# A change to a kernel

A Trainium2 kernel in raw Bass. Each change is traced through the code before it is run; then its result is given, and at the end why.

## The inputs

From the reference program:

~~~python
kernel_name = 'mk_decoder_postln_d1_seqx_r8_88a288'
~~~

The reference program's inputs, by name, type and shape:

~~~text
x: float32 [32, 64, 128]
ctx_1024: float32 [32, 64, 128]
mask_BxS2_fk1: float32 [32, 64]
L0_attn_W_aiv: float32 [128, 3072]
L0_attn_decay_bias: float32 [1024]
L0_attn_W_mix: float32 [1024, 128]
L0_attn_b_mix: float32 [128]
L0_xattn_Wp: float32 [128, 128]
L0_xattn_bp: float32 [128]
L0_ffn_routing_W: float32 [8, 128]
L0_ffn_expert_bias: float32 [8]
L0_ffn_sW1: float32 [128, 64]
L0_ffn_sb1: float32 [64]
L0_ffn_sW2: float32 [64, 128]
L0_ffn_sb2: float32 [128]
L0_ffn_rW1: float32 [8, 128, 64]
L0_ffn_rb1: float32 [8, 64]
L0_ffn_rW2: float32 [8, 64, 128]
L0_ffn_rb2: float32 [8, 128]
~~~

## The kernel

This version passes the check below. Parts that the changes do not touch are left out, as marked.

~~~python
import concourse.bass as bass
from concourse import mybir
from contextlib import ExitStack
def decoder_layer(nc, x, ctx_in, mask, w_aiv, decay_bias, w_mix, b_mix, wp, bp, routing_w,
                  expert_bias, s_w1, s_b1, s_w2, s_b2, r_w1, r_b1, r_w2, r_b2, out):
    F32, BF16, U32 = mybir.dt.float32, mybir.dt.bfloat16, mybir.dt.uint32
    ALU, ACT, AXX = mybir.AluOpType, mybir.ActivationFunctionType, mybir.AxisListType.X
    B, S, D = x.shape
    P = 128
    SEQ_T = P // S
    TILES = B * S // P
    TG = 4
    GROUPS = TILES // TG
    TOK = TG * P
    SEQ_G = TG * SEQ_T
    REC = w_mix.shape[0]
    CT = REC // P
    PAD = S + 1
    LEN = SEQ_G * PAD
    NH = 16
    DK = D // NH
    HH = NH // 2
    PAIRS = HH // 2
    UNITS = 2 * TG
    VC = DK + 1
    E, HID = r_b1.shape
    MT = E * HID // P
    EPS, TINY, CLAMP = 1e-5, 1e-10, 1e-4
    GSTART = 1.0 / TINY
    NEG = -1e9
    with ExitStack() as stack:
        def sb(name, shape, dt=F32):
            return stack.enter_context(nc.sbuf_tensor(name, shape, dt))
        def sem(name):
            return stack.enter_context(nc.semaphore(name))
# ... lines 36 to 47 left out
        NV = CT + MT + 1 + TILES
        R_B1, R_MASK = CT, CT + MT + 1
        vec_rows = sb("vec_rows", [NV, P])
        vec = sb("vec", [P, NV])
# ... lines 52 to 77 left out
        PB = 4
# ... lines 79 to 86 left out
        r2 = sb("r2", [P, TG, D])
        x2 = sb("x2", [P, TG, D])
# ... lines 89 to 98 left out
        r3 = sb("r3", [P, TG, D])
        y_out = r3
        norm_sb = {n: (sb(f"st{n}", [P, TG, 6]), sb(f"mv{n}", [P, TG, 2]),
                       sb(f"ln{n}", [P, TG]), sb(f"rstd{n}", [P, TG])) for n in (1, 2, 3)}
        bank = [stack.enter_context(nc.psum_tensor(f"bank{n}", [P, 512], F32)) for n in range(8)]
        ZA, ZI, ZV, SC, TR, PV, CB, MX = bank
        x_in = [sem(f"x_in{g}") for g in range(GROUPS)]
        ctx_in_s = [sem(f"ctx_in{g}") for g in range(GROUPS)]
        key_in = sem("key_in")
        waiv_in = [sem(f"waiv_in{n}") for n in range(4)]
        small_in = sem("small_in")
        w_in = sem("w_in")
        out_done = sem("out_done")
        ident_made = sem("ident_made")
        const_made = sem("const_made")
        pool_step = sem("pool_step")
        dve_const = sem("dve_const")
        prep_tr = sem("prep_tr")
        prep_copied = sem("prep_copied")
        xb_made = sem("xb_made")
# ... lines 119 to 126 left out
        dev_made = {n: sem(f"dev_made{n}") for n in (1, 2, 3)}
        rstd_made = {n: sem(f"rstd_made{n}") for n in (1, 2, 3)}
        xn_made = {n: sem(f"xn_made{n}") for n in (1, 2, 3)}
# ... lines 130 to 140 left out
        route_step = sem("route_step")
        sp_made, act_made, cf_made = sem("sp_made"), sem("act_made"), sem("cf_made")
        cfT_ready, cfT_made = sem("cfT_ready"), sem("cfT_made")
        cb_ready, hid_ready, silu_made, hw_made = sem("cb_ready"), sem("hid_ready"), sem("silu_made"), sem("hw_made")
        y_ready = sem("y_ready")
        w_in_act = sem("w_in_act")
        kb_made = sem("kb_made")
        pick_step = sem("pick_step")
        eps_col = sb("eps_col", [P, 1])
        PREP = ["vec", "mask", "x0", "wp", "rw", "bias"] + [f"x{g}" for g in range(1, GROUPS)] + \
               [f"c{g}" for g in range(GROUPS)]
        prep_at = lambda name: PREP.index(name) + 1
        prep_bank = lambda n: (SC, MX, TR, PV)[n % 4]
        PREP_BIAS, PREP_ALL = prep_at("bias"), len(PREP)
        PREP_X = [prep_at(f"x{g}") for g in range(GROUPS)]
        EARLY = prep_at("x0")
        SMALL = 12
        DVE_CONSTS = 13
        ROUTE = 5
        PICK = 6
        seqs = lambda buf, ct: buf[:, ct, :].rearrange("p (s k) -> p s k", k=PAD)[:, :, 1:PAD]
        flat = lambda ap: ap.rearrange("p t d -> p (t d)")
        toks = lambda ap: ap.rearrange("p (s k) -> p s k", k=S)
        tile = lambda ap, t: ap[:, t * P:(t + 1) * P]
        def head_start(engine, *sems):
            for s in sems:
                engine.sem_inc(s, 1)
        def groups(body, engine):
            body(0, None, None)
            body(1, 0, None)
            with engine.Fori(2, GROUPS) as i:
                body(i, i - 1, i - 2)
            body(None, GROUPS - 1, GROUPS - 2)
            body(None, None, GROUPS - 1)
        first = lambda g: isinstance(g, int) and g == 0
        block = stack.enter_context(nc.Block())
        @block.sync
        def _(sp):
            sp.sem_inc(out_done, 16)
            tok = lambda a: a.rearrange("(t b) s d -> (b s) t d", b=SEQ_T)
            w3 = w_aiv.rearrange("d (p c) -> d p c", p=3)
            sp.dma_start(x_nat[:, 0:TG, :], tok(x)[:, 0:TG, :]).then_inc(x_in[0], 16)
            for n in range(4):
                cols = slice(n * REC // 4, (n + 1) * REC // 4)
                sp.dma_start(waiv_sb[:, :, cols], w3[:, :, cols]).then_inc(waiv_in[n], 16)
            for g in range(1, GROUPS):
                ts = slice(g * TG, (g + 1) * TG)
                sp.dma_start(x_nat[:, ts, :], tok(x)[:, ts, :]).then_inc(x_in[g], 16)
            for g in range(GROUPS):
                ts = slice(g * TG, (g + 1) * TG)
                sp.dma_start(ctx_nat[:, ts, :], tok(ctx_in)[:, ts, :]).then_inc(ctx_in_s[g], 16)
            for half in range(2):
                sp.dma_start(ctx_key[half * S:(half + 1) * S, :, :],
                             ctx_in.rearrange("b s d -> s b d")).then_inc(key_in, 16)
            sp.dma_start(w1_sb[:, 0:E * HID].rearrange("d (e h) -> d e h", e=E),
                         r_w1.rearrange("e d h -> d e h")).then_inc(w_in, 16)
            sp.dma_start(w1_sb[:, E * HID:], s_w1).then_inc(w_in, 16)
            sp.dma_start(w2_sb[:, 0:MT, :], r_w2.rearrange("(m e) h d -> (e h) m d", e=2)).then_inc(w_in, 16)
            sp.dma_start(w2_sb[0:HID, MT, :], s_w2).then_inc(w_in, 16)
            sp.wait_ge(dve_const, 4)
            sp.dma_start(b2_sb[0:E, :], r_b2).then_inc(w_in, 16)
            sp.dma_start(b2_sb[E:E + 1, :], s_b2.rearrange("(a d) -> a d", a=1)).then_inc(w_in, 16)
            out_t = out.rearrange("(t b) s d -> (b s) t d", b=SEQ_T)
            with sp.Fori(0, GROUPS) as g:
                sp.wait_ge(xn_made[3], g * TG + TG + 1)
                sp.dma_start(out_t[:, bass.ds(g * TG, TG), :], y_out[:, :, :]).then_inc(out_done, 16)
            sp.wait_ge(out_done, 16 * GROUPS + 16)
        @block.gpsimd
        def _(pool):
            head_start(pool, v2_made)
            steps = [0]
            def step(ins):
                steps[0] += 1
                ins.then_inc(pool_step, 1)
                pool.wait_ge(pool_step, steps[0])
            step(nc.gpsimd.memset(ident[:, :], 0.0))
            nc.gpsimd.affine_select(out=ident[:, :], in_=ident[:, :], compare_op=ALU.not_equal, fill=1.0, base=0,
# ... lines 218 to 226 left out
            nc.gpsimd.affine_select(out=sel[:, :, :].rearrange("e m (b h) -> e m b h", b=2),
                                    in_=sel[:, :, :].rearrange("e m (b h) -> e m b h", b=2),
                                    compare_op=ALU.not_equal, fill=1.0, base=0,
                                    pattern=[[-2, MT], [-1, 2], [0, HID]], channel_multiplier=1).then_inc(const_made, 1)
            step(nc.gpsimd.memset(ind[:, :], 0.0))
            nc.gpsimd.affine_select(out=ind[:, :].rearrange("b (c q) -> b c q", c=SEQ_T),
                                    in_=ind[:, :].rearrange("b (c q) -> b c q", c=SEQ_T),
                                    compare_op=ALU.not_equal, fill=1.0, base=0,
                                    pattern=[[-1, SEQ_T], [0, S]], channel_multiplier=1).then_inc(const_made, 1)
            nc.gpsimd.iota(iota_i[:, :], pattern=[[0, TG], [1, E]], base=0, channel_multiplier=0).then_inc(const_made, 1)
            for n in range(TG):
                step(nc.gpsimd.memset(v2[n][:, :, :, :], 0.0))
                step(nc.gpsimd.memset(v2[n][0:S, :, :, DK:VC], 1.0))
                step(nc.gpsimd.memset(v2[n][S:P, :, :, VC + DK:2 * VC], 1.0))
            def square(g, ct):
                pool.wait_ge(a_clamped, g * CT + ct + 1)
                if not first(g):
                    pool.wait_ge(h_made, (g - 1) * CT + ct + 1)
                nc.gpsimd.tensor_tensor(seqs(q_buf, ct), seqs(a_buf, ct), seqs(a_buf, ct), ALU.mult).then_inc(a2_made, 1)
            def keys(g, t):
                if not (first(g) and t < 2):
                    pool.wait_ge(score_ready, g * UNITS + 2 * (t - 1) + 1)
                nc.gpsimd.tensor_tensor(kexp[t % 2][:, :, :],
                                        cT[:, bass.ds(g * TG + t, 1), :].to_broadcast([P, HH, P]),
                                        kmask[:, :, None].to_broadcast([P, HH, P]), ALU.mult).then_inc(kexp_made, 1)
            def values2(g, t):
                if not first(g):
                    pool.wait_ge(pv_ready, (g - 1) * UNITS + 2 * t + 2 + 1)
                pool.wait_ge(kexp_made, g * TG + t + 1)
                for half in range(2):
                    rows = slice(half * S, (half + 1) * S)
                    seq = bass.ds((g * TG + t) * SEQ_T, SEQ_T)
                    src = ctx_key[rows, seq, :].rearrange("k b (n h d) -> k b n h d", h=2, d=DK)[:, :, :, half, :]
                    nc.gpsimd.tensor_tensor(v2[t][rows, :, :, half * VC:half * VC + DK], src,
                                            mask_key[rows, seq][:, :, None, None].to_broadcast([S, SEQ_T, HH, DK]),
                                            ALU.mult).then_inc(v2_made, 1)
                    pool.wait_ge(v2_made, 2 * (g * TG + t) + half + 1 + 1)
            def iteration(gA, gB, gC):
                A, Bs = gA is not None, gB is not None
                for q in range(TG):
# ... lines 267 to 272 left out
                if first(gA):
                    for g in range(GROUPS):
                        pool.wait_ge(prep_copied, PREP_BIAS)
                        pool.wait_ge(prep_copied, PREP_X[g])
                        xg = x_nat[:, g * TG:(g + 1) * TG, :]
                        nc.gpsimd.tensor_tensor(xg, xg, bias_bc[:, None, 0:D].to_broadcast([P, TG, D]),
                                                ALU.add).then_inc(xb_made, 1)
                    pool.wait_ge(prep_copied, PREP_ALL)
                    pool.wait_ge(key_in, 32)
                if A:
                    for t in range(2):
                        keys(gA, t)
                        values2(gA, t)
            groups(iteration, pool)
        @block.tensor
        def _(pe):
            def prep(n):
                name, to = PREP[n], prep_bank(n)
                if n >= 4:
                    pe.wait_ge(prep_copied, n - 3)
                if name == "vec":
                    pe.wait_ge(small_in, 16 * SMALL)
                    pe.wait_ge(dve_const, 1)
                    last = nc.tensor.transpose(to[:, 0:NV], vec_rows[:, :], ident[0:NV, 0:NV])
                elif name == "mask":
                    last = nc.tensor.transpose(to[:, 0:B], mask_rows[:, :, :].rearrange("b c s -> b (c s)"), ident[0:B, 0:B])
                elif name == "wp":
                    last = nc.tensor.transpose(to[:, 0:D], wp_nat[:, :], ident[:, :])
                elif name == "rw":
                    last = nc.tensor.transpose(to[:, 0:E], rw_nat[:, :], ident[0:E, 0:E])
                elif name == "bias":
                    pe.wait_ge(dve_const, 7)
                    last = nc.tensor.matmul(to[:, 0:2 * D + E], ones_row[:, :], row_bias[:, :], start=True, stop=True)
                else:
                    src, came = (x_nat, x_in) if name[0] == "x" else (ctx_nat, ctx_in_s)
                    g = int(name[1:])
                    pe.wait_ge(came[g], 16)
                    for t in range(TG):
                        last = nc.tensor.transpose(tile(to, t), src[:, g * TG + t, :], ident[:, :])
                last.then_inc(prep_tr, 1)
            def project(g, ct):
                if first(g):
                    pe.wait_ge(waiv_in[ct // 2], 16)
                for p, (z, ready) in enumerate(((ZA, za_ready), (ZI, zi_ready), (ZV, zv_ready))):
                    if not (first(g) and ct == 0):
                        pe.wait_ge((a_made, i_made, iv_made)[p], g * CT + ct)
                    nc.tensor.matmul(z[:, :], waiv_sb[:, p, ct * P:(ct + 1) * P], xT[:, bass.ds(g * TOK, TOK)],
                                     start=True, stop=True).then_inc(ready, 1)
            def mix(gA, gC, ct):
                if ct == 0:
                    if first(gA):
                        pe.wait_ge(w_in_act, 16)
                    else:
                        pe.wait_ge(res_made[1], gA)
                    if gC is not None:
                        pe.wait_ge(hw_made, gC * MT + MT + 1)
                pe.wait_ge(h_made, gA * CT + ct + 1)
                states = h_buf[:, ct, :].rearrange("p (s k) -> p s k", k=PAD)[:, :, 1:PAD]
                last = nc.tensor.matmul(CB[:, :], wmix_sb[:, ct, :], states, start=(ct == 0), stop=(ct == CT - 1))
                if ct == CT - 1:
                    last.then_inc(mix_ready, 1)
# ... lines 334 to 338 left out
            def scores(g, u):
                t, half = divmod(u, 2)
                if u == 0:
                    pe.wait_ge(x1T_made, g + 1)
                if half == 0:
                    pe.wait_ge(kexp_made, g * TG + t + 1)
                if u:
                    pe.wait_ge(shifted, g * UNITS + u)
                elif not first(g):
                    pe.wait_ge(res_made[2], g)
                pe.nop(nofuse=True)
                nc.tensor.matmul(SC[:, :], ind[:, :],
                                 key_bias[:, bass.ds(g * TG + t, 1), :].to_broadcast([P, HH, S]),
                                 start=True, stop=False, skip_group_check=True)
                rows = slice(half * S, (half + 1) * S)
                for b in range(SEQ_T):
                    last = nc.tensor.matmul(SC[b * S:(b + 1) * S, :], x1T[rows, t * P + b * S:t * P + (b + 1) * S],
                                            kexp[t % 2][rows, :, b * S:(b + 1) * S],
                                            start=False, stop=True, skip_group_check=True)
                last.then_inc(score_ready, 1)
            def turn_probs(g, u):
                pe.wait_ge(exp_made, g * UNITS + u + 1)
                pe.wait_ge(pT_made, g * UNITS + u + 1)
                for p in range(PAIRS):
                    last = nc.tensor.transpose(tile(TR, p), tile(prob[u % PB], p), ident[:, :])
                last.then_inc(pT_ready, 1)
            def values(g, u):
                t, half = divmod(u, 2)
                pe.wait_ge(pT_made, g * UNITS + u + 1 + 1)
                if half == 0:
                    pe.wait_ge(v2_made, 2 * (g * TG + t + 1) + 1)
                    pe.wait_ge(attn_made, g * TG + t + 1)
                for p in range(PAIRS):
                    pair = half * PAIRS + p
                    for b in range(SEQ_T):
                        last = nc.tensor.matmul(PV[b * S:(b + 1) * S, pair * 2 * VC:(pair + 1) * 2 * VC],
                                                probT[u % 2][:, p * P + b * S:p * P + (b + 1) * S],
                                                v2[t][:, b, pair, :], start=True, stop=True)
                last.then_inc(pv_ready, 1)
# ... lines 378 to 381 left out
            def turn_attn(g):
                pe.wait_ge(attn_made, g * TG + TG + 1)
                pe.wait_ge(pT_made, g * UNITS + UNITS + 1)
                turn(TR, attn).then_inc(attnT_ready, 1)
# ... lines 386 to 392 left out
            def turn_x2(g):
                pe.wait_ge(xn_made[2], g * TG + TG + 1)
                pe.wait_ge(res_made[3], g + 1)
                turn(MX, x2).then_inc(x2T_ready, 1)
# ... lines 397 to 403 left out
            def hidden(g, m):
                width = P if m < MT else HID
                if m == 1:
                    pe.wait_ge(lg_made, g + 1)
                elif m >= 2:
                    pe.wait_ge(silu_made, g * (MT + 1) + m - 1 + 1)
                nc.tensor.matmul((MX, CB)[m % 2][0:width, :], w1_sb[:, m * P:m * P + width], x2T[:, :],
                                 start=True, stop=True).then_inc(hid_ready, 1)
# ... lines 412 to 417 left out
            def spread_cf(g, m):
                if m == 0:
                    pe.wait_ge(cfT_made, g + 1)
                else:
                    pe.wait_ge(hw_made, g * MT + m + 1)
                nc.tensor.matmul(CB[:, :], sel[:, m, :], cfT[:, :], start=True, stop=True).then_inc(cb_ready, 1)
            def experts_out(g, part):
                if part == 0:
                    pe.wait_ge(silu_made, (g + 1) * (MT + 1) + 1)
                if part >= 2:
                    pe.wait_ge(hw_made, g * MT + part)
                for t in range(TG):
                    if part == 0:
                        lhsT, rhs = tile(cfT, t), b2_sb[:, :]
                    elif part == 1:
                        lhsT, rhs = tile(hs[0:HID, MT, :], t), w2_sb[0:HID, MT, :]
                    else:
                        lhsT, rhs = tile(hw[:, part - 2, :], t), w2_sb[:, part - 2, :]
                    last = nc.tensor.matmul(tile(MX, t), lhsT, rhs, start=(part == 0 and t == 0),
                                            stop=(part == MT + 1), skip_group_check=True)
                if part == MT + 1:
                    last.then_inc(y_ready, 1)
# ... lines 440 to 546 left out
                    out_proj(gB)
                if C:
                    experts_out(gC, 5)
                if A:
                    mix(gA, gC, 1)
                    mix(gA, gC, 2)
                    mix(gA, gC, 3)
                    mix(gA, gC, 4)
                    mix(gA, gC, 5)
            head_start(pe, score_ready, pT_ready, pv_ready, attnT_ready, x1T_ready)
            pe.wait_ge(ident_made, 1)
            pe.wait_ge(small_in, 16 * SMALL)
            for n in range(EARLY):
                prep(n)
            pe.wait_ge(prep_copied, EARLY)
            groups(iteration, pe)
        @block.scalar
        def _(act):
            head_start(act, silu_made, pT_made, dev_made[1], dev_made[2], dev_made[3])
            row = lambda v: v.rearrange("(a n) -> a n", a=1)
            act.wait_ge(dve_const, 2)
            act.dma_start(vec_rows[0:CT, :], decay_bias.rearrange("(c p) -> c p", p=P)).then_inc(small_in, 16)
            act.dma_start(vec_rows[R_B1:R_B1 + MT, :], r_b1.rearrange("(m e) h -> m (e h)", e=2)).then_inc(small_in, 16)
            act.dma_start(vec_rows[R_B1 + MT:R_B1 + MT + 1, 0:HID], row(s_b1)).then_inc(small_in, 16)
            act.dma_start(vec_rows[R_MASK:NV, :], mask.rearrange("(t b) s -> t (b s)", b=SEQ_T)).then_inc(small_in, 16)
            for c in range(SEQ_T):
                act.dma_start(mask_rows[:, c, :], mask).then_inc(small_in, 16)
            act.dma_start(mask_pair[:, :, :], mask.rearrange("(t b) s -> b t s", b=SEQ_T)).then_inc(small_in, 16)
            act.dma_start(row_bias[0:1, 0:D], row(b_mix)).then_inc(small_in, 16)
            act.dma_start(row_bias[0:1, D:2 * D], row(bp)).then_inc(small_in, 16)
            act.dma_start(row_bias[0:1, 2 * D:], row(expert_bias)).then_inc(small_in, 16)
            act.dma_start(wp_nat[:, :], wp).then_inc(small_in, 16)
            act.dma_start(rw_nat[:, :], routing_w).then_inc(small_in, 16)
            act.dma_start(wmix_sb[:, :, :], w_mix.rearrange("(c p) d -> p c d", p=P)).then_inc(w_in_act, 16)
            def prep_copy(n):
                name, src = PREP[n], prep_bank(n)
                dst = {"vec": vec[:, :], "mask": mask_key[:, :], "wp": wpT[:, :], "rw": rwT[:, :], "bias": bias_bc[:, :]}.get(name)
# ... lines 584 to 588 left out
            def gates(g, ct):
                act.wait_ge(za_ready, g * CT + ct + 1)
                if not first(g):
                    act.wait_ge(h_made, (g - 1) * CT + ct + 1)
                nc.scalar.activation(seqs(a_buf, ct), toks(ZA[:, :]), ACT.Sigmoid, bias=vec[:, ct:ct + 1]).then_inc(a_made, 1)
                act.wait_ge(zi_ready, g * CT + ct + 1)
                if not first(g):
                    act.wait_ge(sig_made, (g - 1) * CT + ct + 1)
                nc.scalar.activation(iv_buf[:, ct, :], ZI[:, :], ACT.Sigmoid).then_inc(i_made, 1)
            def gate_sqrt(g, ct):
                act.wait_ge(a2_made, g * CT + ct + 1)
                nc.scalar.activation(seqs(q_buf, ct), seqs(q_buf, ct), ACT.Sqrt, bias=1.0, scale=-1.0).then_inc(s_made, 1)
            def exps(g, u):
                act.wait_ge(shifted, g * UNITS + u + 1)
                nc.scalar.activation(prob[u % PB][:, :], prob[u % PB][:, :], ACT.Exp).then_inc(exp_made, 1)
            def probs_turned(g, u):
                act.wait_ge(pT_ready, g * UNITS + u + 1 + 1)
                act.wait_ge(pv_ready, g * UNITS + max(0, u - 1) + 1)
                nc.scalar.activation(probT[u % 2][:, :], TR[:, :], ACT.Copy).then_inc(pT_made, 1)
            def deviation(n, g):
                act.wait_ge(mv_made[n], g * TG + TG)
                act.wait_ge(rstd_made[n], g + 1)
                nc.scalar.activation(norm_sb[n][2][:, :], norm_sb[n][1][:, :, 1], ACT.Sqrt,
                                     bias=eps_col[:, :]).then_inc(dev_made[n], 1)
            def mix_copied(g):
                act.wait_ge(mix_ready, g + 1)
                act.wait_ge(score_ready, g * UNITS + 1)
                nc.scalar.activation(mixT[:, :], CB[:, :], ACT.Copy).then_inc(mixT_made, 1)
            def x1_copied(g):
                act.wait_ge(x1T_ready, g + 2)
                nc.scalar.activation(x1T[:, :], TR[:, :], ACT.Copy).then_inc(x1T_made, 1)
            def attn_copied(g):
                act.wait_ge(attnT_ready, g + 2)
                nc.scalar.activation(attnT[:, :], TR[:, :], ACT.Copy).then_inc(attnT_made, 1)
            def x2_copied(g):
                act.wait_ge(x2T_ready, g + 1)
                nc.scalar.activation(x2T[:, :], MX[:, :], ACT.Copy).then_inc(x2T_made, 1)
            def route_exp(g):
                act.wait_ge(nabs_made, g + 1)
                nc.scalar.activation(rt[1][:, :, :], rt[0][:, :, :], ACT.Exp).then_inc(expl_made, 1)
            def route_ln(g):
                act.wait_ge(route_step, g * ROUTE + 1)
                nc.scalar.activation(rt[3][:, :, :], rt[2][:, :, :], ACT.Ln).then_inc(ln1p_made, 1)
            def route_sqrt(g):
                act.wait_ge(sp_made, g + 1)
                nc.scalar.activation(rt[9][:, :, :], rt[8][:, :, :], ACT.Sqrt).then_inc(act_made, 1)
            def combine_copied(g):
                act.wait_ge(cfT_ready, g + 1)
                nc.scalar.activation(cfT[0:E + 1, :], CB[0:E + 1, :], ACT.Copy).then_inc(cfT_made, 1)
# ... lines 638 to 716 left out
                    gate_sqrt(gA, 7)
                if first(gA):
                    for n in range(EARLY, len(PREP)):
                        prep_copy(n)
                if Bs:
                    attn_copied(gB)
                    deviation(2, gB)
                if C:
                    deviation(3, gC)
            def silu(g, m):
                width = P if m < MT else HID
                act.wait_ge(hid_ready, g * (MT + 1) + m + 1)
                nc.scalar.activation(hs[0:width, m, :], (MX, CB)[m % 2][0:width, :], ACT.Silu,
                                     bias=vec[0:width, R_B1 + m:R_B1 + m + 1]).then_inc(silu_made, 1)
            for n in range(EARLY):
                prep_copy(n)
            act.wait_ge(prep_copied, EARLY)
            act.wait_ge(dve_const, DVE_CONSTS)
            groups(iteration, act)
        @block.vector
        def _(dve):
            head_start(dve, attn_made, hw_made, res_made[3], rstd_made[1], rstd_made[2], rstd_made[3], xn_made[1], xn_made[2], xn_made[3])
            nc.vector.memset(vec_rows[:, :], 0.0).then_inc(dve_const, 1)
            nc.vector.memset(row_bias[:, :], 0.0).then_inc(dve_const, 1)
            nc.vector.memset(ones_row[:, :], 0.0).then_inc(dve_const, 1)
            nc.vector.memset(b2_sb[:, :], 0.0).then_inc(dve_const, 1)
            nc.vector.memset(key_bias[:, :, :], 0.0).then_inc(dve_const, 1)
            nc.vector.memset(cfT[:, :], 0.0).then_inc(dve_const, 1)
            dve.wait_ge(dve_const, 3)
            nc.vector.memset(ones_row[0:1, :], 1.0).then_inc(dve_const, 1)
            nc.vector.memset(eps_col[:, :], EPS).then_inc(dve_const, 1)
            nc.vector.memset(cf[:, :, E:], 1.0).then_inc(dve_const, 1)
            pads = lambda buf: buf.rearrange("p (s k) -> p s k", k=PAD)[:, :, 0]
            nc.vector.memset(restart[:, :], 0.0).then_inc(dve_const, 1)
            nc.vector.memset(a_buf[:, :, :].rearrange("p c (s k) -> p (c s) k", k=PAD)[:, :, 0], 0.0).then_inc(dve_const, 1)
            nc.vector.memset(q_buf[:, :, :].rearrange("p c (s k) -> p (c s) k", k=PAD)[:, :, 0], 0.0).then_inc(dve_const, 1)
            dve.wait_ge(dve_const, 10)
            nc.vector.memset(pads(restart[:, :]), GSTART).then_inc(dve_const, 1)
            dve.wait_ge(small_in, 16 * SMALL)
            nc.vector.tensor_scalar(key_bias[0:SEQ_T, :, :], mask_pair[:, :, :], 0.0, NEG, ALU.is_equal, ALU.mult).then_inc(kb_made, 1)
            dve.wait_ge(const_made, 3)
            nc.vector.tensor_copy(flat(iota_f[:, :, :]), iota_i[:, :]).then_inc(kb_made, 1)
            dve.wait_ge(dve_const, DVE_CONSTS)
            dve.wait_ge(kb_made, 2)
            def clamp_gate(g, ct):
                dve.wait_ge(a_made, g * CT + ct + 1)
                nc.vector.tensor_scalar(seqs(a_buf, ct), seqs(a_buf, ct), TINY, 1.0, ALU.max, ALU.min).then_inc(a_clamped, 1)
                dve.wait_ge(i_made, g * CT + ct + 1)
                dve.wait_ge(zv_ready, g * CT + ct + 1)
                nc.vector.tensor_tensor(iv_buf[:, ct, :], ZV[:, :], iv_buf[:, ct, :], ALU.mult).then_inc(iv_made, 1)
            def scan_decay(g, ct):
                dve.wait_ge(a_clamped, g * CT + ct + 1)
                if not first(g) and ct == 0:
                    dve.wait_ge(mix_ready, g)
                nc.vector.tensor_tensor_scan(h_buf[:, ct, :], a_buf[:, ct, :], restart[:, :], 0.0,
                                             ALU.mult, ALU.add).then_inc(g_made, 1)
            def scan_state(g, ct):
                at = g * CT + ct + 1
                dve.wait_ge(s_made, at)
                dve.wait_ge(iv_made, at)
                nc.vector.scalar_tensor_tensor(seqs(q_buf, ct), seqs(q_buf, ct), CLAMP, toks(iv_buf[:, ct, :]),
                                               ALU.max, ALU.mult).then_inc(sig_made, 1)
                dve.wait_ge(sig_made, at)
                dve.wait_ge(g_made, at)
                nc.vector.scalar_tensor_tensor(q_buf[:, ct, :], h_buf[:, ct, :], 1.0, q_buf[:, ct, :],
                                               ALU.min, ALU.mult).then_inc(u_made, 1)
                dve.wait_ge(u_made, at)
                nc.vector.tensor_tensor_scan(h_buf[:, ct, :], a_buf[:, ct, :], q_buf[:, ct, :], 0.0,
                                             ALU.mult, ALU.add).then_inc(h_made, 1)
            def shift(g, u):
                s3 = lambda a: a.rearrange("p (h k) -> p h k", k=S)
                dve.wait_ge(score_ready, g * UNITS + u + 1 + 1)
                nc.vector.tensor_reduce(smax[:, u % 2, :], s3(SC[:, :]), AXX, ALU.max).then_inc(max_made, 1)
                dve.wait_ge(max_made, g * UNITS + u + 1)
                dve.wait_ge(pT_ready, g * UNITS + max(0, u - PB + 1) + 1)
                nc.vector.tensor_tensor(s3(prob[u % PB][:, :]), s3(SC[:, :]),
                                        smax[:, u % 2, :].unsqueeze(2).to_broadcast([P, HH, S]),
                                        ALU.subtract).then_inc(shifted, 1)
            def attend(g, t):
                pv = PV[:, 0:NH * VC].rearrange("p (h c) -> p h c", c=VC)
                dve.wait_ge(pv_ready, g * UNITS + 2 * t + 2 + 1)
                nc.vector.reciprocal(rden[:, t % 2, :], pv[:, :, DK]).then_inc(rden_made, 1)
                dve.wait_ge(rden_made, g * TG + t + 1)
                dve.wait_ge(maskq_made, g + 1)
                nc.vector.tensor_scalar(rdenm[:, t % 2, :], rden[:, t % 2, :], mask_q[:, t:t + 1], None,
                                        ALU.mult).then_inc(rdenm_made, 1)
                dve.wait_ge(rdenm_made, g * TG + t + 1)
                if t == 0:
                    dve.wait_ge(attnT_ready, g + 1)
                nc.vector.tensor_tensor(attn[:, t, :].rearrange("p (h c) -> p h c", c=DK), pv[:, :, 0:DK],
                                        rdenm[:, t % 2, :].unsqueeze(2).to_broadcast([P, NH, DK]),
                                        ALU.mult).then_inc(attn_made, 1)
            def stats(n, g, r):
                st, mv, ln, rs = norm_sb[n]
                dve.wait_ge(res_made[n], g + (2 if n == 3 else 1))
                for t in range(TG):
                    nc.vector.bn_stats(st[:, t, :], r[:, t, :]).then_inc(st_made[n], 1)
                dve.wait_ge(dev_made[n], g + 1)
                for t in range(TG):
                    dve.wait_ge(st_made[n], g * TG + t + 1)
                    dve.nop(nofuse=True)
                    nc.vector.bn_aggr(mv[:, t, :], st[:, t, :]).then_inc(mv_made[n], 1)
            def normalise(n, g, r, xn):
                st, mv, ln, rs = norm_sb[n]
                dve.wait_ge(dev_made[n], g + 2)
                nc.vector.reciprocal(rs[:, :], ln[:, :]).then_inc(rstd_made[n], 1)
                dve.wait_ge(rstd_made[n], g + 2)
                for t in range(TG):
                    nc.vector.tensor_scalar(xn[:, t, :], r[:, t, :], mv[:, t, 0:1], rs[:, t:t + 1],
                                            ALU.subtract, ALU.mult).then_inc(xn_made[n], 1)
            def residual1(g):
                dve.wait_ge(mix_turned, g + 1)
                dve.wait_ge(x1T_ready, g + 1)
                dve.wait_ge(xb_made, g + 1)
                nc.vector.tensor_tensor(flat(r1[:, :, :]), CB[:, :],
                                        x_nat[:, bass.ds(g * TG, TG), :].rearrange("p t d -> p (t d)"),
                                        ALU.add).then_inc(res_made[1], 1)
                stats(1, g, r1)
            def norm1(g):
                normalise(1, g, r1, x1)
            def residual2(g):
                dve.wait_ge(wp_ready, g + 1)
                if not first(g):
# ... lines 840 to 844 left out
                stats(2, g, r2)
            def route_logits(g):
                dve.wait_ge(lg_ready, g + 1)
                nc.vector.tensor_tensor(lg[:, :, :], CB[:, 0:TG * E].rearrange("p (t e) -> p t e", e=E),
                                        bias_bc[:, None, 2 * D:].to_broadcast([P, TG, E]), ALU.add).then_inc(lg_made, 1)
                dve.wait_ge(lg_made, g + 1)
                nc.vector.scalar_tensor_tensor(rt[0][:, :, :], lg[:, :, :], -1.0, lg[:, :, :], ALU.mult, ALU.min).then_inc(nabs_made, 1)
                for t in range(TG):
                    nc.vector.max(top[:, t, :], lg[:, t, :]).then_inc(top_made, 1)
                for t in range(TG):
                    dve.wait_ge(top_made, g * TG + t + 1)
                    dve.nop(nofuse=True)
                    nc.vector.max_index(top_i[:, t, :], top[:, t, :], lg[:, t, :]).then_inc(topi_made, 1)
                dve.wait_ge(topi_made, g * TG + TG)
                nc.vector.tensor_copy(top_f[:, :, :], top_i[:, :, :]).then_inc(topf_made, 1)
            e, u, dlt, dg, rc = rt[1], rt[2], rt[4], rt[5], rt[6]
            def route_log(g):
                step = lambda n: dve.wait_ge(route_step, g * ROUTE + n)
                dve.wait_ge(expl_made, g + 1)
                nc.vector.tensor_scalar(u[:, :, :], e[:, :, :], 1.0, None, ALU.add).then_inc(route_step, 1)
                step(1)
                nc.vector.tensor_scalar(dlt[:, :, :], u[:, :, :], 1.0, None, ALU.subtract).then_inc(route_step, 1)
                nc.vector.tensor_scalar(rt[11][:, :, :], u[:, :, :], 1.0, None, ALU.is_equal).then_inc(route_step, 1)
                step(2)
                nc.vector.tensor_scalar(dg[:, :, :], dlt[:, :, :], 1e-30, None, ALU.max).then_inc(route_step, 1)
                step(4)
                nc.vector.reciprocal(rc[:, :, :], dg[:, :, :]).then_inc(route_step, 1)
                dve.wait_ge(topf_made, g + 1)
                pick = lambda n: top_f[:, :, n:n + 1].to_broadcast([P, TG, E])
# ... lines 874 to 876 left out
                nc.vector.tensor_tensor(rt[10][:, :, :], rt[10][:, :, :], rt[7][:, :, :], ALU.add).then_inc(pick_step, 1)
            def route_softplus(g):
                dve.wait_ge(ln1p_made, g + 1)
                dve.wait_ge(route_step, g * ROUTE + 5)
                nc.vector.tensor_tensor(rt[3][:, :, :], rt[3][:, :, :], rc[:, :, :], ALU.mult).then_inc(pick_step, 1)
                dve.wait_ge(pick_step, g * PICK + 4)
                nc.vector.tensor_tensor(rt[3][:, :, :], rt[3][:, :, :], rt[11][:, :, :], ALU.add).then_inc(pick_step, 1)
                dve.wait_ge(pick_step, g * PICK + 5)
                nc.vector.tensor_tensor(rt[3][:, :, :], rt[3][:, :, :], e[:, :, :], ALU.mult).then_inc(pick_step, 1)
                dve.wait_ge(pick_step, g * PICK + 6)
                nc.vector.scalar_tensor_tensor(rt[8][:, :, :], lg[:, :, :], 0.0, rt[3][:, :, :], ALU.max, ALU.add).then_inc(sp_made, 1)
            def route_combine(g):
                dve.wait_ge(act_made, g + 1)
                nc.vector.tensor_tensor(cf[:, :, 0:E], rt[9][:, :, :], rt[10][:, :, :], ALU.mult).then_inc(cf_made, 1)
            def weigh(g, m):
                dve.wait_ge(cb_ready, g * MT + m + 1)
                dve.wait_ge(silu_made, g * (MT + 1) + m + 1 + 1)
                nc.vector.tensor_tensor(hw[:, m, :], CB[:, :], hs[:, m, :], ALU.mult).then_inc(hw_made, 1)
            def residual3(g):
                dve.wait_ge(y_ready, g + 1)
                dve.wait_ge(out_done, 16 * g + 16)
                nc.vector.tensor_tensor(flat(r3[:, :, :]), MX[:, :], flat(x2[:, :, :]), ALU.add).then_inc(res_made[3], 1)
                stats(3, g, r3)
            def norm3(g):
                normalise(3, g, r3, y_out)
            def query_mask(g):
                dve.wait_ge(prep_copied, PREP_ALL)
                nc.vector.tensor_copy(mask_q[:, :], vec[:, bass.ds(R_MASK + g * TG, TG)]).then_inc(maskq_made, 1)
            def iteration(gA, gB, gC):
                A, Bs, C = gA is not None, gB is not None, gC is not None
                if C:
                    normalise(2, gC, r2, x2)
                if A:
                    clamp_gate(gA, 0)
                if Bs:
                    residual1(gB)
                if A:
                    clamp_gate(gA, 1)
                if Bs:
                    norm1(gB)
                    query_mask(gB)
                if C:
                    route_logits(gC)
                if A:
                    clamp_gate(gA, 2)
                    scan_decay(gA, 0)
                    scan_decay(gA, 1)
                if Bs:
                    shift(gB, 0)
                if A:
# ... lines 927 to 986 left out
                if Bs:
                    residual2(gB)
                if A:
                    scan_state(gA, 6)
                if C:
                    residual3(gC)
                if A:
                    scan_state(gA, 7)
                if C:
                    norm3(gC)
            groups(iteration, dve)
_INS = ['x', 'ctx_1024', 'mask_BxS2_fk1', 'L0_attn_W_aiv', 'L0_attn_decay_bias', 'L0_attn_W_mix',
        'L0_attn_b_mix', 'L0_xattn_Wp', 'L0_xattn_bp', 'L0_ffn_routing_W', 'L0_ffn_expert_bias',
        'L0_ffn_sW1', 'L0_ffn_sb1', 'L0_ffn_sW2', 'L0_ffn_sb2', 'L0_ffn_rW1', 'L0_ffn_rb1',
        'L0_ffn_rW2', 'L0_ffn_rb2']
_OUTS = [((32, 64, 128), 'float32')]
def kernel(**inputs):
    import numpy as _np
    import concourse.bacc as _bacc
    from concourse import mybir as _mybir
# ... lines 1007 to 1009 left out
    for name in _INS:
        a = _np.ascontiguousarray(inputs[name])
        arrays[f"in_{name}_dram"] = a
        args.append(nc.dram_tensor(f"in_{name}_dram", a.shape, _mybir.dt.from_np(a.dtype), kind="ExternalInput").ap())
    for i, (shape, dtype) in enumerate(_OUTS):
        dt = _mybir.dt.from_np(_np.dtype(dtype))
        args.append(nc.dram_tensor(f"out_{i}_dram", shape, dt, kind="ExternalOutput").ap())
# ... lines 1017 to 1020 left out
~~~

## The check

Each version is built for the chip and then run in the instruction-level simulator with its race detector on. The run must end, and the outputs must be finite and agree with the reference within bounds. A version can fail by a data race, a semaphore race, a deadlock, NaN or inf, wrong values, a read of memory that it has not written, or a refusal by the build. The simulator fills memory that was never written with NaN and refuses most reads of bytes that still belong to an earlier tile.

## Change 1, to the kernel above

~~~diff
--- before.py
+++ after.py
@@ -106,7 +106,7 @@
         ctx_in_s = [sem(f"ctx_in{g}") for g in range(GROUPS)]
         key_in = sem("key_in")
         waiv_in = [sem(f"waiv_in{n}") for n in range(4)]
-        small_in = sem("small_in")
+        vec_in, small_in = sem("vec_in"), sem("small_in")
         w_in = sem("w_in")
         out_done = sem("out_done")
         ident_made = sem("ident_made")
@@ -147,14 +147,14 @@
         kb_made = sem("kb_made")
         pick_step = sem("pick_step")
         eps_col = sb("eps_col", [P, 1])
-        PREP = ["vec", "mask", "x0", "wp", "rw", "bias"] + [f"x{g}" for g in range(1, GROUPS)] + \
+        PREP = ["x0", "vec", "mask", "wp", "rw", "bias"] + [f"x{g}" for g in range(1, GROUPS)] + \
                [f"c{g}" for g in range(GROUPS)]
         prep_at = lambda name: PREP.index(name) + 1
         prep_bank = lambda n: (SC, MX, TR, PV)[n % 4]
         PREP_BIAS, PREP_ALL = prep_at("bias"), len(PREP)
         PREP_X = [prep_at(f"x{g}") for g in range(GROUPS)]
-        EARLY = prep_at("x0")
-        SMALL = 12
+        EARLY = prep_at("vec")
+        SMALL = 8
         DVE_CONSTS = 13
         ROUTE = 5
         PICK = 6
@@ -165,13 +165,13 @@
         def head_start(engine, *sems):
             for s in sems:
                 engine.sem_inc(s, 1)
-        def groups(body, engine):
+        def groups(body, drain, engine):
             body(0, None, None)
             body(1, 0, None)
             with engine.Fori(2, GROUPS) as i:
                 body(i, i - 1, i - 2)
-            body(None, GROUPS - 1, GROUPS - 2)
-            body(None, None, GROUPS - 1)
+            drain(GROUPS - 1, GROUPS - 2)
+            drain(None, GROUPS - 1)
         first = lambda g: isinstance(g, int) and g == 0
         block = stack.enter_context(nc.Block())
         @block.sync
@@ -243,6 +243,13 @@
                 if not first(g):
                     pool.wait_ge(h_made, (g - 1) * CT + ct + 1)
                 nc.gpsimd.tensor_tensor(seqs(q_buf, ct), seqs(a_buf, ct), seqs(a_buf, ct), ALU.mult).then_inc(a2_made, 1)
+            def norm3(g):
+                pool.wait_ge(rstd_made[3], g + 2)
+                pool.nop(nofuse=True)
+                mv, rs = norm_sb[3][1], norm_sb[3][3]
+                for t in range(TG):
+                    nc.gpsimd.tensor_scalar(r3[:, t, :], r3[:, t, :], mv[:, t, 0:1], rs[:, t:t + 1],
+                                            ALU.subtract, ALU.mult).then_inc(xn_made[3], 1)
             def keys(g, t):
                 if not (first(g) and t < 2):
                     pool.wait_ge(score_ready, g * UNITS + 2 * (t - 1) + 1)
@@ -283,15 +290,25 @@
                     for t in range(2):
                         keys(gA, t)
                         values2(gA, t)
-            groups(iteration, pool)
+                if gC is not None:
+                    norm3(gC)
+            def drain(gB, gC):
+                if gB is not None:
+                    for t in (2, 3):
+                        keys(gB, t)
+                        values2(gB, t)
+                norm3(gC)
+            groups(iteration, drain, pool)
         @block.tensor
         def _(pe):
             def prep(n):
                 name, to = PREP[n], prep_bank(n)
                 if n >= 4:
                     pe.wait_ge(prep_copied, n - 3)
+                if n == EARLY:
+                    pe.wait_ge(small_in, 16 * SMALL)
                 if name == "vec":
-                    pe.wait_ge(small_in, 16 * SMALL)
+                    pe.wait_ge(vec_in, 16 * 4)
                     pe.wait_ge(dve_const, 1)
                     last = nc.tensor.transpose(to[:, 0:NV], vec_rows[:, :], ident[0:NV, 0:NV])
                 elif name == "mask":
@@ -553,24 +570,100 @@
                     mix(gA, gC, 3)
                     mix(gA, gC, 4)
                     mix(gA, gC, 5)
+            def drain(gB, gC):
+                Bs, C = gB is not None, gC is not None
+                if C:
+                    turn_x2(gC)
+                if Bs:
+                    mix(gB, None, 6)
+                    mix(gB, None, 7)
+                    turn_mix(gB)
+                if C:
+                    logits(gB, gC)
+                    hidden(gC, 0)
+                    hidden(gC, 1)
+                if Bs:
+                    turn_x1(gB)
+                    scores(gB, 0)
+                if C:
+                    hidden(gC, 2)
+                if Bs:
+                    scores(gB, 1)
+                if C:
+                    hidden(gC, 3)
+                if Bs:
+                    scores(gB, 2)
+                if C:
+                    hidden(gC, 4)
+                if Bs:
+                    scores(gB, 3)
+                    turn_probs(gB, 0)
+                    scores(gB, 4)
+                    turn_probs(gB, 1)
+                    values(gB, 0)
+                if C:
+                    turn_cf(gC)
+                if Bs:
+                    scores(gB, 5)
+                    turn_probs(gB, 2)
+                    values(gB, 1)
+                if C:
+                    spread_cf(gC, 0)
+                    experts_out(gC, 0)
+                if Bs:
+                    turn_probs(gB, 3)
+                if C:
+                    spread_cf(gC, 1)
+                if Bs:
+                    values(gB, 2)
+                    scores(gB, 6)
+                if C:
+                    experts_out(gC, 1)
+                if Bs:
+                    values(gB, 3)
+                if C:
+                    spread_cf(gC, 2)
+                    experts_out(gC, 2)
+                if Bs:
+                    scores(gB, 7)
+                if C:
+                    spread_cf(gC, 3)
+                    experts_out(gC, 3)
+                if Bs:
+                    turn_probs(gB, 4)
+                    values(gB, 4)
+                    turn_probs(gB, 5)
+                if C:
+                    experts_out(gC, 4)
+                if Bs:
+                    values(gB, 5)
+                    turn_probs(gB, 6)
+                    values(gB, 6)
+                if C:
+                    experts_out(gC, 5)
+                if Bs:
+                    turn_probs(gB, 7)
+                    values(gB, 7)
+                    turn_attn(gB)
+                    out_proj(gB)
             head_start(pe, score_ready, pT_ready, pv_ready, attnT_ready, x1T_ready)
             pe.wait_ge(ident_made, 1)
-            pe.wait_ge(small_in, 16 * SMALL)
             for n in range(EARLY):
                 prep(n)
             pe.wait_ge(prep_copied, EARLY)
-            groups(iteration, pe)
+            groups(iteration, drain, pe)
         @block.scalar
         def _(act):
             head_start(act, silu_made, pT_made, dev_made[1], dev_made[2], dev_made[3])
             row = lambda v: v.rearrange("(a n) -> a n", a=1)
-            act.wait_ge(dve_const, 2)
-            act.dma_start(vec_rows[0:CT, :], decay_bias.rearrange("(c p) -> c p", p=P)).then_inc(small_in, 16)
-            act.dma_start(vec_rows[R_B1:R_B1 + MT, :], r_b1.rearrange("(m e) h -> m (e h)", e=2)).then_inc(small_in, 16)
-            act.dma_start(vec_rows[R_B1 + MT:R_B1 + MT + 1, 0:HID], row(s_b1)).then_inc(small_in, 16)
-            act.dma_start(vec_rows[R_MASK:NV, :], mask.rearrange("(t b) s -> t (b s)", b=SEQ_T)).then_inc(small_in, 16)
+            act.wait_ge(dve_const, 1)
+            act.dma_start(vec_rows[0:CT, :], decay_bias.rearrange("(c p) -> c p", p=P)).then_inc(vec_in, 16)
+            act.dma_start(vec_rows[R_B1:R_B1 + MT, :], r_b1.rearrange("(m e) h -> m (e h)", e=2)).then_inc(vec_in, 16)
+            act.dma_start(vec_rows[R_B1 + MT:R_B1 + MT + 1, 0:HID], row(s_b1)).then_inc(vec_in, 16)
+            act.dma_start(vec_rows[R_MASK:NV, :], mask.rearrange("(t b) s -> t (b s)", b=SEQ_T)).then_inc(vec_in, 16)
             for c in range(SEQ_T):
                 act.dma_start(mask_rows[:, c, :], mask).then_inc(small_in, 16)
+            act.wait_ge(dve_const, 2)
             act.dma_start(mask_pair[:, :, :], mask.rearrange("(t b) s -> b t s", b=SEQ_T)).then_inc(small_in, 16)
             act.dma_start(row_bias[0:1, 0:D], row(b_mix)).then_inc(small_in, 16)
             act.dma_start(row_bias[0:1, D:2 * D], row(bp)).then_inc(small_in, 16)
@@ -723,6 +816,58 @@
                     deviation(2, gB)
                 if C:
                     deviation(3, gC)
+            def drain(gB, gC):
+                Bs, C = gB is not None, gC is not None
+                if C:
+                    x2_copied(gC)
+                if Bs:
+                    mix_copied(gB)
+                    deviation(1, gB)
+                if C:
+                    silu(gC, 0)
+                if Bs:
+                    x1_copied(gB)
+                if C:
+                    silu(gC, 1)
+                    silu(gC, 2)
+                    silu(gC, 3)
+                    silu(gC, 4)
+                if Bs:
+                    nc.scalar.preload_act_table_set("natural_log_exp_and_others")
+                if C:
+                    nc.scalar.preload_act_table_set("natural_log_exp_and_others")
+                    route_exp(gC)
+                if Bs:
+                    exps(gB, 0)
+                if C:
+                    route_ln(gC)
+                if Bs:
+                    exps(gB, 1)
+                    exps(gB, 2)
+                    exps(gB, 3)
+                    probs_turned(gB, 0)
+                    probs_turned(gB, 1)
+                if C:
+                    route_sqrt(gC)
+                if Bs:
+                    probs_turned(gB, 2)
+                if C:
+                    combine_copied(gC)
+                if Bs:
+                    probs_turned(gB, 3)
+                    nc.scalar.preload_act_table_set("natural_log_exp_and_others")
+                    exps(gB, 4)
+                    exps(gB, 5)
+                    exps(gB, 6)
+                    exps(gB, 7)
+                    probs_turned(gB, 4)
+                    probs_turned(gB, 5)
+                    probs_turned(gB, 6)
+                    probs_turned(gB, 7)
+                    attn_copied(gB)
+                    deviation(2, gB)
+                if C:
+                    deviation(3, gC)
             def silu(g, m):
                 width = P if m < MT else HID
                 act.wait_ge(hid_ready, g * (MT + 1) + m + 1)
@@ -731,8 +876,7 @@
             for n in range(EARLY):
                 prep_copy(n)
             act.wait_ge(prep_copied, EARLY)
-            act.wait_ge(dve_const, DVE_CONSTS)
-            groups(iteration, act)
+            groups(iteration, drain, act)
         @block.vector
         def _(dve):
             head_start(dve, attn_made, hw_made, res_made[3], rstd_made[1], rstd_made[2], rstd_made[3], xn_made[1], xn_made[2], xn_made[3])
@@ -812,14 +956,21 @@
                 for t in range(TG):
                     nc.vector.bn_stats(st[:, t, :], r[:, t, :]).then_inc(st_made[n], 1)
                 dve.wait_ge(dev_made[n], g + 1)
+                if n == 3:
+                    dve.wait_ge(xn_made[3], g * TG + 1)
                 for t in range(TG):
                     dve.wait_ge(st_made[n], g * TG + t + 1)
                     dve.nop(nofuse=True)
                     nc.vector.bn_aggr(mv[:, t, :], st[:, t, :]).then_inc(mv_made[n], 1)
+            def inverse(n, g):
+                st, mv, ln, rs = norm_sb[n]
+                dve.wait_ge(dev_made[n], g + 2)
+                if n == 3 and not first(g):
+                    dve.wait_ge(xn_made[3], g * TG + 1)
+                nc.vector.reciprocal(rs[:, :], ln[:, :]).then_inc(rstd_made[n], 1)
             def normalise(n, g, r, xn):
                 st, mv, ln, rs = norm_sb[n]
-                dve.wait_ge(dev_made[n], g + 2)
-                nc.vector.reciprocal(rs[:, :], ln[:, :]).then_inc(rstd_made[n], 1)
+                inverse(n, g)
                 dve.wait_ge(rstd_made[n], g + 2)
                 for t in range(TG):
                     nc.vector.tensor_scalar(xn[:, t, :], r[:, t, :], mv[:, t, 0:1], rs[:, t:t + 1],
@@ -897,8 +1048,6 @@
                 dve.wait_ge(out_done, 16 * g + 16)
                 nc.vector.tensor_tensor(flat(r3[:, :, :]), MX[:, :], flat(x2[:, :, :]), ALU.add).then_inc(res_made[3], 1)
                 stats(3, g, r3)
-            def norm3(g):
-                normalise(3, g, r3, y_out)
             def query_mask(g):
                 dve.wait_ge(prep_copied, PREP_ALL)
                 nc.vector.tensor_copy(mask_q[:, :], vec[:, bass.ds(R_MASK + g * TG, TG)]).then_inc(maskq_made, 1)
@@ -910,11 +1059,10 @@
                     clamp_gate(gA, 0)
                 if Bs:
                     residual1(gB)
-                if A:
-                    clamp_gate(gA, 1)
-                if Bs:
                     norm1(gB)
                     query_mask(gB)
+                if A:
+                    clamp_gate(gA, 1)
                 if C:
                     route_logits(gC)
                 if A:
@@ -993,8 +1141,58 @@
                 if A:
                     scan_state(gA, 7)
                 if C:
-                    norm3(gC)
-            groups(iteration, dve)
+                    inverse(3, gC)
+            def drain(gB, gC):
+                Bs, C = gB is not None, gC is not None
+                if C:
+                    normalise(2, gC, r2, x2)
+                if Bs:
+                    residual1(gB)
+                    norm1(gB)
+                    query_mask(gB)
+                if C:
+                    route_logits(gC)
+                if Bs:
+                    shift(gB, 0)
+                    shift(gB, 1)
+                if C:
+                    route_log(gC)
+                if Bs:
+                    shift(gB, 2)
+                if C:
+                    route_softplus(gC)
+                if Bs:
+                    shift(gB, 3)
+                    shift(gB, 4)
+                if C:
+                    route_combine(gC)
+                if Bs:
+                    shift(gB, 5)
+                if C:
+                    weigh(gC, 0)
+                if Bs:
+                    attend(gB, 0)
+                if C:
+                    weigh(gC, 1)
+                if Bs:
+                    shift(gB, 6)
+                if C:
+                    weigh(gC, 2)
+                if Bs:
+                    attend(gB, 1)
+                    shift(gB, 7)
+                if C:
+                    weigh(gC, 3)
+                if Bs:
+                    attend(gB, 2)
+                if C:
+                    residual3(gC)
+                if Bs:
+                    attend(gB, 3)
+                    residual2(gB)
+                if C:
+                    inverse(3, gC)
+            groups(iteration, drain, dve)
 _INS = ['x', 'ctx_1024', 'mask_BxS2_fk1', 'L0_attn_W_aiv', 'L0_attn_decay_bias', 'L0_attn_W_mix',
         'L0_attn_b_mix', 'L0_xattn_Wp', 'L0_xattn_bp', 'L0_ffn_routing_W', 'L0_ffn_expert_bias',
         'L0_ffn_sW1', 'L0_ffn_sb1', 'L0_ffn_sW2', 'L0_ffn_sb2', 'L0_ffn_rW1', 'L0_ffn_rb1',
~~~

### Trace

1. The hunks, in order.
- `small_in` is joined by a new semaphore `vec_in`.
- `PREP` becomes x0, vec, mask, wp, rw, bias, x1..x3, c0..c3. `EARLY` goes from 3 to 2 and `SMALL` from 12 to 8.
- `groups` takes a separate `drain` body for its last two calls.
- Pool gains `norm3`, in place on `r3`, reading `mv` and `rs` of norm 3 and incrementing `xn_made[3]`; it also gains a drain.
- PE waits on `small_in` at `n == EARLY`, and on `vec_in` for vec; it gains a drain.
- ACT sends four DMAs to `vec_in`, moves its `dve_const` 2 wait later, drops its `DVE_CONSTS` wait and gains a drain.
- DVE: `stats` gets an `xn_made[3]` wait, `inverse` is split out, `norm3` is removed, `norm1` and `query_mask` move before `clamp_gate(gA, 1)`, and there is a drain.

2. Sizes: B=32, S=64, D=128, so SEQ_T=2, TILES=16, TG=4, GROUPS=4, UNITS=8, CT=8 (from `mix` 0..7), MT=4.

3. Are the DMA totals right? `vec_in` gets decay_bias, r_b1, s_b1 and mask: 4×16, and PE waits `16 * 4`. `small_in` gets 2 mask_rows, mask_pair, 3 row_bias, wp and rw, which is 8. Both waits ask for the full total, which the Trainium skill on DMA semaphores gives as the only value that proves landing. DVE's read of `mask_pair` still waits for all 8.

4. Are DMA destinations initialised first? `vec_rows` is the first memset, and ACT waits `dve_const` 1. `row_bias` is the second, and the wait for 2 stands ahead of its DMAs. `mask_rows` has no printed memset. The order holds.

5. Prep banks by n%4: x0 SC, vec MX, mask TR, wp PV, rw SC (waits `prep_copied` 1 = x0 copied), bias MX (waits 2 = vec copied), x1 TR (waits 3). Each reuse is after the copy. Mask, wp, rw and bias come after the n=2 wait on `small_in`, and bias still waits `dve_const` 7, the ones row. ACT needs `vec` and xT for `gates(0, 0)`, and it waits `prep_copied` 2, covering both. Pool's in-place bias add waits `PREP_BIAS`=6 and `PREP_X[g]`; x0's value 1 is covered by 6. `mask_key` is read by Pool after PREP_ALL. The loop that issues the later preps on PE is left out; ACT's starts at `EARLY`. Nothing is assumed about PE's.

6. What did ACT's removed wait for 13 protect? `eps_col` is written by DVE as one of the 13. `deviation` waits `mv_made`, incremented by DVE after its own wait for all 13, so it is ordered. `cfT` is written by ACT only after `cfT_ready`, whose route data passes through DVE. `q_buf` is touched by Pool after `a_clamped`, again past DVE's wait. `a_buf`: `gates(0, 0)` can now run beside memset 11. The memset covers `[:, :, 0]` of each 65-element record. `seqs` writes `1:PAD`, elements 1 to 64. The bytes are disjoint, so no same-byte access exists. `clamp_gate` and the scans come after the wait for 13.

7. Pool `norm3(g)`: is every input complete? It waits `rstd_made[3] >= g + 2`. Head start gives 1, so g=0 needs the real reciprocal. The reciprocal waited `dev_made[3]` g+2, ACT's sqrt waited all four `mv_made`, and each bn_aggr waited its bn_stats, which waited `res_made[3]`. So `r3`, `mv` and `rs` are written, and the bn_stats reads of `r3` are done before the overwrite. All operands are SBUF fp32, which GpSimd may access. The four instructions touch disjoint t, and each core stays on its own partitions, so the stale cross-core case in the Trainium skill's GPSIMD reference does not arise.

8. Can DVE overwrite what Pool still reads?
- `mv` at g: bn_aggr waits `xn_made[3] >= 4g + 1`, that is head 1 plus four per earlier group. g=0: 1; g=1: 5; g=3: 13. All Pool reads of g-1 are done.
- `rs`: the same wait in `inverse`; in the loop `first` is False for a register index, and i=2 gives 1, met by the head start.
- `r3`: `residual3` waits `out_done` 16g+16, meaning store g-1 landed, and that store waited `xn_made[3] >= 4(g-1)+5`.
The store itself waits 4g+5, all four Pool writes.

9. `xn_made[3]` is now raised by DVE's head start and by Pool. Can a wait be met by the wrong one? Pool's first increment follows `rstd_made[3]`=2, which DVE raises after its head increments in its own stream. The order is therefore fixed and 4g+1 has one meaning.

10. Does Pool's placement make a cycle? In iteration i it runs keys and values2 for gA, then `norm3(gC)`. `keys(gA,0)` needs `score_ready` 8gA-1, scores u=5 of gB; `values2(gA,1)` needs values u=3 of gB. Both occur in the same iteration, needing nothing from `norm3(gC)`. DVE's need for `norm3(gC)` arises at the next `residual3`. No cycle.

11. DVE now runs `norm1(gB)` before `clamp_gate(gA, 1)`. It waits for ACT's `deviation(1, gB)`. If ACT issued `gates(gA, 2)` first, that needs ZA and ZI of ct 2, whose own waits are `a_made` and `i_made` at 8g+2, given by gates 1. Gates 3 would be stuck behind PE's ZV(2), which waits for `iv_made` 8g+2. ACT's loop order is in left-out lines. The printed drain has deviation 1 second in its Bs work, right after `mix_copied`, which makes a place after gates 3 unlikely, but it is not shown.

12. Drain (3, 2), run by hand.
- DVE: normalise 2, residual1, norm1, route_logits. PE: turn_mix, logits, hidden 0 and 1; hidden 1 waits `lg_made`, given by route_logits. ACT does deviation 1 before silu 0.
- ACT reaches route_exp after silu 4; hidden 4 sits after scores 2, which needs shift 1, issued before route_log. Good.
- scores 3 needs shift 2, after route_log, whose exp is available. shift 4 needs turn_probs 0 and scores 4; kexp for t=2 comes from Pool's drain, needing `score_ready` 8g+3.
- values 0 needs probs_turned 0, after exps 3, after shift 3, after route_softplus; route_ln is earlier on ACT.
- turn_cf needs route_sqrt, placed after probs_turned 1; turn_probs 1 is already issued. spread_cf 1 needs weigh 0. values 2 needs attend 0, which needs values 1. scores 7 needs shift 6, behind weigh 1, behind spread_cf 1. spread_cf 3 needs weigh 2, which needs spread_cf 2. shift 7 follows scores 7.
- values 4 needs probs_turned 4, after exps 7, after shift 7. values 6 needs attend 2, placed before residual3; experts_out 5 follows values 6 and feeds residual3. attend 3 comes after it, as values 7 does.
- ACT ends deviation 2 then 3; DVE ends residual2 then inverse 3. They match.
Drain (None, 3) is only the C subset; its residual3 needs `norm3(2)`, from Pool's previous drain.

13. Drain on Pool covers `keys` and `values2` for t=2,3. With t=0,1 from iteration 3 that makes 16 `kexp_made`, matching `g * TG + t + 1` at g=3, t=3. The bodies of logits, turn_mix, turn_cf, turn_x1, out_proj and residual2 are not visible and left open.

14. No printed line gives a fault. The riskiest new access is Pool's late read of norm 3's `mv`, closed by `dve.wait_ge(xn_made[3], g * TG + 1)` before bn_aggr. Remaining doubt lies in the unseen ACT order of step 11 and the disjoint overlap on `a_buf`. The forecast is that the version passes.

Verdict before the run: it passes the check (chance of passing: 83 in 100).

### Result

The version passed the check.

## Why change 1 passed

A near version deadlocked:

~~~text
DeadlockException: Deadlock detected!
simulate(): machine quiescent with 33 timeline(s) still parked — deadlock:
  core 0 I-1510: parked on SemWait { wait: SyncWait { sync_type: semaphore, id: 191, ant_name: Some("cfT_made"), wait_mode: sem_ge_imm, wait_value: Some(3), wait_reg: None }, receive_overhead_ns: 29 }
  core 0 I-2202: parked on SemWait { wait: SyncWait { sync_type: semaphore, id: 166, ant_name: Some("pT_ready"), wait_mode: sem_ge_imm, wait_value: Some(29), wait_reg: None }, receive_overhead_ns: 4 }
[cut]
~~~

From that version to this one:

~~~diff
--- before.py
+++ after.py
@@ -246,4 +246,5 @@
             def norm3(g):
                 pool.wait_ge(rstd_made[3], g + 2)
+                pool.nop(nofuse=True)
                 mv, rs = norm_sb[3][1], norm_sb[3][3]
                 for t in range(TG):
@@ -851,8 +852,8 @@
                 if Bs:
                     probs_turned(gB, 2)
+                if C:
+                    combine_copied(gC)
+                if Bs:
                     probs_turned(gB, 3)
-                if C:
-                    combine_copied(gC)
-                if Bs:
                     nc.scalar.preload_act_table_set("natural_log_exp_and_others")
                     exps(gB, 4)
~~~

The new ACT drain could most easily have broken where softmax work crosses routing work. In `drain(3, 2)` PE issues `turn_probs(gB, 2)`, `values(gB, 1)`, then `spread_cf(gC, 0)`, which waits `cfT_made` at 2+1=3. Only after that does it issue `turn_probs(gB, 3)`. `cfT_made` comes from `combine_copied(gC)` on ACT. In the passing version that call stands right after `probs_turned(gB, 2)`, which PE has already served, and before `probs_turned(gB, 3)`. Its own input, `cfT_ready`, belongs to `turn_cf(gC)` (body left out), issued before `spread_cf`.

The near version put `probs_turned(gB, 3)` first. It waits `pT_ready` at 24+3+1+1=29. The head start, 24 earlier transposes and units 0 to 2 give 28, so the 29th is `turn_probs(gB, 3)`, behind `spread_cf`. The message shows both ends, `cfT_made` 3 and `pT_ready` 29. That PE and ACT are the parked engines is read from the code. The rule comes from the code: each engine's waits block everything behind them in its stream.

The added `pool.nop(nofuse=True)` is also in the near diff, but it touches neither parked semaphore; its effect alone is not run.

On a chip. No chip run of this version is shown, and a pass in the simulator leaves that open.

The trace in hindsight. The forecast was right. Step 12 carried it, yet it missed the decisive pair: it checked `turn_cf` and `spread_cf 1`, but never `cfT_made` for `spread_cf(gC, 0)` against ACT's `combine_copied(gC)` and `probs_turned(gB, 3)`. Its order claims hold as far as they go, and the rest of its counts recompute. Step 11 rested on ACT's unseen loop order, a guess; the result settles that it does not deadlock in the simulator. Step 6's overlap on `a_buf` raised no race, as its disjoint elements predict. Step 13's left-out bodies caused no failure in the run.

To carry over. When a drain body interleaves two groups across engines, pair every wait in one engine's stream with its producer's place in the other's, including the small copy between `turn_cf` and `spread_cf`. Check what stands before each producer.
